# A change to a kernel

A Trainium2 kernel in raw Bass. Each change is traced through the code before it is run; then its result is given, and at the end why.

## The inputs

From the reference program:

~~~python
kernel_name = 'mk_xattn_ffn_d1_seqx_r4_ca4cc9'
~~~

The reference program's inputs, by name, type and shape:

~~~text
x: float32 [2, 512, 256]
ctx_1024: float32 [2, 1024, 256]
L0_xattn_W_Q: float32 [256, 256]
L0_xattn_b_Q: float32 [256]
L0_xattn_W_K: float32 [256, 256]
L0_xattn_b_K: float32 [256]
L0_xattn_W_V: float32 [256, 256]
L0_xattn_b_V: float32 [256]
L0_xattn_W_O: float32 [256, 256]
L0_xattn_b_O: float32 [256]
L0_ffn_router_w: float32 [8, 256]
L0_ffn_router_bias: float32 [8]
L0_ffn_sw1: float32 [256, 512]
L0_ffn_sw3: float32 [256, 512]
L0_ffn_sw2: float32 [512, 256]
L0_ffn_ew1: float32 [8, 256, 256]
L0_ffn_ew2: float32 [8, 256, 256]
~~~

## The kernel

This version passes the check below. Parts that the changes do not touch are left out, as marked.

~~~python
from contextlib import ExitStack
import concourse.bass as bass
from concourse import mybir
F32 = mybir.dt.float32
F32R = mybir.dt.float32r
BF16 = mybir.dt.bfloat16
I32 = mybir.dt.int32
ALU = mybir.AluOpType
ACT = mybir.ActivationFunctionType
AX = mybir.AxisListType
P = 128
B, S, T, D = 2, 512, 1024, 256
NH, DK = 16, 16
NE, HS = 8, 512
HT = HS // P
N = 512
KT = D // P
GH = 4
NG = B * NH // GH
HG = NH // GH
QT = S // P
KP = T // P // 2
UG = GH * KP
NU = NG * UG
H_FIRST = 9
LEAD = 22
TERMS = 3
HP = P // 2
RSTEP = HP // DK
BIAS_ROW = TERMS
ZERO_ROW = BIAS_ROW + 2 * RSTEP
DVE_ENDS = 6
WARM = 16
EPS = 1e-5
PARTS_RING = 6
SLOTS = 3
PR = 8
EARLY = NE
NTL = EARLY + NE + 9
XW = D + 1
XV = 8
NQ = (NTL + 1) // 2
SHARED = EARLY // 2
YR = 6
EW = 8
EXPERT = 2048
LOADS = ((0, 2), (2, 4), (4, EARLY), (8, 10), (10, 12), (12, 18), (18, NTL))
def xattn_ffn(nc, x, ctxT, wqT, wkT, wvT, woP, smalls, bias_rows, sw1, sw3, sw2, ew1, ew2, out):
# ... lines 49 to 55 left out
    NJ = len(jobs)
    kq_jobs = [j for j in jobs if j[0] in "KQ"]
    kq_of = {j: c for c, j in enumerate(kq_jobs)}
    def job_frees(i, upto):
        return sum(1 for n in range(upto) if n % 4 == i)
# ... lines 61 to 106 left out
    steps = [("stats", 0), ("rstd", 0), ("split", 0), ("split", 1), ("norm1", 0), ("split", 2), ("split", 3)]
# ... lines 108 to 127 left out
    steps += [("h", 0), ("norm", NG - 1), ("h_up", 0), ("h_lo", 0), ("h_part", 1, 0, 0), ("h_part", 1, 0, 1)]
    steps += [("h_part", 1, 1, 0), ("oproj", 1), ("h_part", 1, 1, 1), ("h", 1), ("h_part", 2, 0, 0), ("h_part", 2, 0, 1)]
    steps += [("stats2", 1, t) for t in range(4)] + [("var2", 1), ("h_part", 2, 1, 0), ("tx", 0), ("tx_lo", 0)]
    steps += [("h_part", 2, 1, 1), ("h", 2), ("h_up", 1), ("gelu_table",), ("th", 0), ("norm2", 1), ("tx", 1)]
    steps += [("tx_lo", 1), ("tt", 0), ("h_up", 2), ("xpose2", 1), ("th", 1), ("tt_lo", 0), ("tx", 2), ("h_lo", 1)]
    steps += [("exp_table",)] + [("logits", 1, t) for t in range(4)] + [("router", 1), ("silu_table",), ("ty", 0)]
    steps += [("tt", 1), ("h_part", 3, 0, 0), ("h_part", 3, 0, 1), ("h_part", 3, 1, 0), ("h_part", 3, 1, 1)]
    steps += [("choose", 1, 0), ("choose", 1, 1), ("tx_lo", 2), ("tt_lo", 1), ("rank", 1), ("h", 3), ("gelu_table",)]
    steps += [("th", 2), ("place", 1, 0), ("place", 1, 1), ("ty", 1), ("h_up", 3), ("tx", 3), ("tx_lo", 3), ("tt", 2)]
    steps += [("tt_lo", 2), ("silu_table",), ("h_mm", 4), ("h", 4), ("gelu_table",), ("h_lo", 2), ("h_lo", 3), ("th", 3)]
    steps += [("ty", 2), ("y", 0, 0), ("h_up", 4), ("y", 0, 1), ("experts", 1), ("tt", 3), ("add_y", 0, 0), ("tt_lo", 3)]
    steps += [("y", 0, 2), ("y", 0, 3), ("silu_table",), ("ty", 3), ("add_y", 0, 1), ("h_lo", 4), ("gates", 1)]
    steps += [("h_mm", 5), ("h", 5), ("h_up", 5), ("h_lo", 5), ("h_mm", 6), ("h", 6), ("tx", 4), ("gelu_table",), ("tx_lo", 4)]
    steps += [("h_up", 6), ("tx", 5), ("th", 4), ("tx_lo", 5), ("h_lo", 6)]
    for q in range(6, NQ + 3):
        for kind, r in (("tx", q), ("th", q - 1), ("tt", q - 2), ("ty", q - 3)):
            if SHARED <= r < NQ:
                steps.append((kind, r))
                if kind in ("tx", "tt"):
                    steps.append((kind + "_lo", r))
        if 0 <= q - NQ + 1 < 4:
            steps.append(("combine", 0, q - NQ + 1))
    steps.append(("silu_table",))
    steps += [("h_mm", 7), ("h", 7), ("h_up", 7), ("h_lo", 7)]
    steps += [("y_part", k) for k in range(HT)] + [("add_y", 1, 0), ("add_y", 1, 1)]
    steps += [("combine", 1, t) for t in range(4)]
    def tiles_of(q):
        return range(2 * q, min(2 * q + 2, NTL))
    def width(q):
        return D * len(tiles_of(q))
    ring_at = {}
    for st in steps:
        if st[0] == "unit" and st[2] is not None:
            ring_at[("max", st[2])] = len(ring_at)
        if st[0] in ("max", "xpose2", "rank") or st == ("negmax", 0) or st[0] == "h_mm":
            ring_at[("h", st[1]) if st[0] == "h_mm" else st] = len(ring_at)
        if st[0] == "oproj_part" and st[2:] == (0, 0):
            ring_at[("oproj", st[1])] = len(ring_at)
# ... lines 166 to 180 left out
    ALL_TILES = len(tile_at)
    def tiles_upto(n):
        return tile_at[("score", n, 1)] + 1
    NSW = 6
    NCH = NSW + 2 * NE
# ... lines 186 to 189 left out
    def chunk_src(c):
        if c < NSW:
            return sw_src[c]
        q = (c - NSW) // 2 % NE
        return (ew1, ew2)[(c - NSW) % 2][q].rearrange("(k p) n -> p k n", p=P)
    with ExitStack() as ctx:
        def sb(name, shape, dt):
            return ctx.enter_context(nc.sbuf_tensor(name, shape, dt))
        def sem(name):
            return ctx.enter_context(nc.semaphore(name))
        psum = ctx.enter_context(nc.psum_tensor("psum", [P, 8, N], F32))
        bank = [psum[:, i, :] for i in range(8)]
        acc = bank[3]
        x_sb = sb("x_sb", [P, 8, D], F32)
        EWT = sb("EWT", [P, 2 * NE, 1024], F32R)
        R1 = EWT[:, 0:8, :]
        SWH = sb("SWH", [P, NSW, 1024], F32R)
        WH = sb("WH", [P, 10, N], F32R)
        XT = sb("XT", [P, 8, N], F32R)
        PB = sb("PB", [P, PR, 2 * N], F32)
        VA = sb("VA", [P, B, 8, NH, DK + 1], F32)
        S2 = sb("S2", [P, 4, 1024], F32R)
        slots = [(t[:, i:i + 2, :], t[:, i + 2:i + 4, :]) for t, i in ((EWT, 12), (S2, 0), (EWT, 8))]
        QS = [q.rearrange("p a b -> p (a b)").rearrange("p (j t) -> p j t", j=GH) for q, _ in slots]
        KS = [k.rearrange("p a b -> p (a b)").rearrange("p (j t) -> p j t", j=GH) for _, k in slots]
        RAW = sb("RAW", [P, 2, N], F32)
        TMP = sb("TMP", [P, 3, N], F32)
        RU = sb("RU", [P, N], F32R)
# ... lines 218 to 256 left out
        WK, WQ, WV = 0, 1, 2
# ... lines 258 to 260 left out
        U = [TMP[:, 0, :], TMP[:, 1, :]]
        RC = TMP[:, 2, :]
# ... lines 263 to 272 left out
        def rows_of(lo, hi):
            return xgp[:, lo - XV:hi - XV] if XV <= lo < XV + 10 else xgv[:, lo % (XV + 10):(hi - 1) % (XV + 10) + 1]
        ys = [va[1][:, i * N:(i + 1) * N] for i in range(4)] + [TMP[:, i, :] for i in range(2)]
        hs = [RAW[:, i, :] for i in range(2)]
        xb = [[WH[:, 2 * i + u, :] for u in range(2)] for i in range(2)]
        hb = [[WH[:, 4 + 2 * i + u, :] for u in range(2)] for i in range(2)]
        yk = PB[:, 0:4, 0:N].rearrange("p t (k n) -> p t k n", k=2)
# ... lines 280 to 282 left out
        before = sb("before", [P, NE, NE], F32)
# ... lines 284 to 289 left out
        gk = kept[:, 0:16].rearrange("p (b k t) -> p b k t", b=B, k=2)
# ... lines 291 to 296 left out
        qs_d = [nc.dram_tensor(f"qs_d{m}", (B, 2, 2, DK, GH, N) if m == 0 else (B, 2, DK, 2, GH, N), F32,
                               kind="Internal").ap() for m in range(2)]
        xs_d = nc.dram_tensor("xs_d", (NTL * P, XW), F32, kind="Internal").ap()
        ys_d = nc.dram_tensor("ys_d", (NTL * P + 2 * B * S, D), F32, kind="Internal").ap()
        ks_d = [nc.dram_tensor(f"ks_d{m}", (B, 2, 2, 2, DK, GH, N) if m == 0 else (B, 2, 2, DK, 2, GH, N), F32,
# ... lines 302 to 364 left out
        both_ready = sem("both_ready")
        texp_ready = sem("texp_ready")
        pos_ready = sem("pos_ready")
        ids_ready = sem("ids_ready")
        blank_ready = sem("blank_ready")
        xs_filled = sem("xs_filled")
        x_copied = [sem(f"x_copied{b}") for b in range(B)]
        x_sorted = [sem(f"x_sorted{b}") for b in range(B)]
        xs_loaded = [sem(f"xs_loaded{i}") for i in range(len(LOADS))]
        ys_stored = [sem(f"ys_stored{i}") for i in range(YR)]
        yk_loaded = [sem(f"yk_loaded{i}") for i in range(4)]
        combined = sem("combined")
        sums_turned = sem("sums_turned")
        sums_spread = sem("sums_spread")
        sums_read = sem("sums_read")
        y_half = sem("y_half")
        x_turned = sem("x_turned")
        x_hi = sem("x_hi")
        x_lo = sem("x_lo")
        h_done = sem("h_done")
        gelu_done = sem("gelu_done")
        h_turned = sem("h_turned")
        h_hi = sem("h_hi")
        h_lo = sem("h_lo")
        y_done = sem("y_done")
        y_out = sem("y_out")
        block = ctx.enter_context(nc.Block())
        def ring_bank(st, i=0):
            return bank[4 + 2 * (ring_at[st] % 2) + i]
        def slot_empty(st):
            return ring_empty[ring_at[st] % 2]
        def freed(st):
            return ring_empty[ring_at[st] % 2], ring_at[st] // 2 + 1
        def h_bank(p, i):
            return bank[2 + i] if p == 1 else ring_bank(("h", p), i)
        def stack_count(g):
            return 16 * (3 * TERMS * (g // SLOTS + 1) + 2 * (g // SLOTS) + (2 if g % SLOTS else TERMS))
        def store_count(c):
            return 16 * (2 if kq_jobs[c][:3] == ("K", 1, 0) else 1)
        def ys_count(q):
            return 16 * sum(len(tiles_of(r)) for r in range(q + 1) if r % YR == q % YR)
        def kq_bias(kind, m):
            return bqk[:, m:m + 1] if kind == "Q" else bqk[:, 2 + m:3 + m]
        def wait_first_bias(eng):
            eng.wait_ge(*freed(("negmax", 0)))
            eng.wait_ge(stk_loaded[1], stack_count(1))
            eng.wait_ge(stk_loaded[2], 32)
        def bias_row(eng, g, r):
            c, row = r // 2, r % 2 * HP + BIAS_ROW + RSTEP * (r // 2)
            eng.dma_start(raw(QS[g % SLOTS][row:row + 1, :, :]), nrow[GH * c:GH * c + GH, :]).then_inc(bias_loaded[g % 2], 16)
        @block.sync
        def _(sp):
            xt = x.rearrange("(b p t) d -> p b t d", b=B, p=P)
            sp.dma_start(x_sb[:, 0:4, :], xt[:, 0]).then_inc(ld_x[0], 16)
            sp.dma_start(wraw[:, WK], wkT).then_inc(ld_w[WK], 16)
            sp.dma_start(PB[:, 0, :], ctxT[0]).then_inc(ld_ctx[0], 16)
# ... lines 421 to 423 left out
            sp.dma_start(wraw[:, WV], wvT).then_inc(ld_w[WV], 16)
            sp.dma_start(x_sb[:, 4:8, :], xt[:, 1]).then_inc(ld_x[1], 16)
            sp.dma_start(PB[:, 2:4, :], ctxT[2:4].rearrange("c p n -> p c n")).then_inc(ld_ctx[2], 16)
            def wait_parts(c):
                n = jobs.index(kq_jobs[c])
                sp.wait_ge(job_free[n % 4], n // 4 + 1)
                if c >= PARTS_RING:
                    sp.wait_ge(kq_lo, c - PARTS_RING + 1)
            def store_parts(c):
# ... lines 433 to 435 left out
                if m:
                    dst = ks_d[m][b, :, tb] if kind == "K" else qs_d[m][b]
                    sp.dma_start(dst.rearrange("c d l j t -> (d l j) c t"), src).then_inc(kq_stored[c], 16)
                elif b and kind == "Q":
                    sp.dma_start(qs_d[m][b].rearrange("c l d j t -> (l d j) c t"), src).then_inc(kq_stored[c], 16)
                else:
                    for l in range(1 - b, 2):
# ... lines 443 to 445 left out
            def fill_first_stack(c):
                kind, b, m, tb = kq_jobs[c]
                if c == 0:
                    sp.wait_ge(ks_init, 1)
                    sp.wait_ge(qs_init, 1)
                wait_parts(c)
                src = raw(parts[c])
                for half in ((tb,) if kind == "K" else range(2)):
                    for r, term in enumerate((0, 0, 1) if kind == "K" else (0, 1, 0)):
                        dst = (KS if kind == "K" else QS)[0][half * HP + r:(half + 1) * HP:RSTEP, :, :]
                        sp.dma_start(raw(dst), src[0:HP, term, :]).then_inc(stk_loaded[0], 16)
            def copy_const_rows(s):
                for stk in (KS, QS):
                    sp.dma_start(raw(stk[s][BIAS_ROW::RSTEP, :, :]), raw(stk[0][BIAS_ROW::RSTEP, :, :]))\
                        .then_inc(stk_loaded[s], 16)
# ... lines 461 to 481 left out
            def load_bias(g):
                if g:
                    sp.wait_ge(exp_done, tile_at[("negmax", g)] + 1)
                else:
                    wait_first_bias(sp)
                for r in range(4) if g else range(2):
                    bias_row(sp, g, r)
            def load_chunk(c):
                if c == 0:
                    for done in range(len(kq_jobs) - PARTS_RING, len(kq_jobs)):
                        sp.wait_ge(kq_stored[done], store_count(done))
                if c >= 2:
                    sp.wait_ge(w_split, c - 1)
                dst = RAW[:, c % 2, :]
                if c >= 4:
                    dst = dst.rearrange("p (k n) -> p k n", k=2)
                sp.dma_start(dst, chunk_src(c)).then_inc(wraw_loaded[c % 2], 16)
            for c in range(3):
                fill_first_stack(c)
# ... lines 501 to 511 left out
            def sums_out(g):
                sp.wait_ge(u_ready, g + 1)
                if g:
                    sp.wait_ge(su_recip, g)
                sp.dma_start(sums16[:, :], U[g % 2][DK::32, :]).then_inc(su_loaded, 16)
            def sums_in(g):
                sp.wait_ge(su_split, g + 1)
                if g:
                    done = ("sums", g - 1)
                    sp.wait_ge(*((scores_done, tile_at[done] + 1) if done in tile_at else (ring_full, ring_at[done] + 1)))
                for i in range(2):
                    sp.dma_start(raw(RU[DK + i::32, :]), raw(rsum_hl[:, i, :])).then_inc(ru_loaded, 16)
            def copy_x(b):
                sp.wait_ge(xn_ready, 12 + 4 * b)
                sp.wait_ge(pv_done, 4 * HG * KP * (b + 1))
                dst = xq[b].rearrange("p (t c) -> p t c", c=XW)
                sp.dma_start(dst[:, :, 0:D], xn[:, 4 * b:4 * b + 4, :]).then_inc(x_copied[b], 16)
            def fill_xs():
                sp.wait_ge(blank_ready, 1)
                src = blank.rearrange("p (o c) -> p o c", o=1).broadcast_to([P, NTL, XW])
                sp.dma_start(xs_d.rearrange("(n p) c -> p n c", p=P), src).then_inc(xs_filled, 16)
            def load_xs(i):
                lo, hi = LOADS[i]
                if lo == 0:
                    sp.wait_ge(xs_filled, 16)
                    sp.wait_ge(x_sorted[0], 16 * 2 * 4)
                if lo == EARLY:
                    sp.wait_ge(x_sorted[1], 16 * 2 * 4)
                if lo == XV + 10:
                    sp.wait_ge(x_lo, SHARED)
                sp.dma_start(rows_of(lo, hi), xs_d[lo * P:hi * P, :].rearrange("(n p) c -> p n c", p=P))\
                    .then_inc(xs_loaded[i], 16)
# ... lines 544 to 566 left out
            for b in range(B):
                last = NQ if b else SHARED + NE // 2
                for q in range(last - YR, last):
                    sp.wait_ge(ys_stored[q % YR], ys_count(q))
                if b:
                    sp.wait_ge(combined, 4)
                first = NTL * P + 2 * S * b
                src = ys_d[first:first + 2 * S, :].rearrange("(k p t) d -> p t k d", k=2, t=4)
                for t in range(4):
                    sp.dma_start(yk[:, t], src[:, t]).then_inc(yk_loaded[t], 16)
                for i in range(2):
                    sp.wait_ge(combined, 4 * b + 2 * i + 2)
                    t = 4 * b + 2 * i
                    sp.dma_start(ot[:, b, 2 * i:2 * i + 2, :], x_sb[:, t:t + 2, :]).then_inc(stored, 16)
            sp.wait_ge(stored, 64)
        @block.gpsimd
        def _(pool):
# ... lines 584 to 607 left out
            for e in range(NE):
                pool.memset(desc[:, e:e + 1], float(NE - e)).then_inc(consts, 1)
            def guess_rstd(n, ts):
                pool.wait_ge(var_ready, n)
                pool.tensor_tensor(rstd0[:, ts], ve[:, ts], mhalf[:, :], ALU.pow).then_inc(rstd_guess, 1)
            for st in steps:
                if st[0] == "rstd":
# ... lines 615 to 629 left out
            def negated_maxima(g):
                hi, lo = nhl[:, g % 2, :, 0, :], nhl[:, g % 2, :, 1, :]
                nv = negm[:, g % 2].rearrange("p j q -> p q j")
                pool.wait_ge(*freed(("max", UG * g + UG - 1)))
                if g == 2:
                    pool.wait_ge(ring_full, ring_at[("negmax", 0)] + 1)
                elif g > 2:
                    pool.wait_ge(scores_done, tile_at[("negmax", g - 2)] + 1)
                pool.tensor_scalar(hi, nv, 1.0, 1.0, ALU.mult, ALU.mult).then_inc(pool_chain, 1)
                splits_done[0] += 1
                pool.wait_ge(pool_chain, splits_done[0])
                pool.tensor_tensor(lo, nv, raw(hi), ALU.subtract).then_inc(negm_ready, 1)
# ... lines 642 to 653 left out
            for t in range(8):
                pool.tensor_tensor(x_sb[:, t, :], x_sb[:, t, :], bo_sb[:, :], ALU.add).then_inc(bo_added, 1)
            def split_chunk(c):
                pool.wait_ge(wraw_loaded[c % 2], 16 * (c // 2 + 1))
# ... lines 658 to 672 left out
            def split_reciprocals(g):
                pool.wait_ge(su_recip, g + 1)
                if g:
                    pool.wait_ge(ru_loaded, 32 * g)
                pool.tensor_scalar(rsum_hl[:, 0], rsum16[:, :], 1.0, 1.0, ALU.mult, ALU.mult).then_inc(pool_chain, 1)
                splits_done[0] += 1
                pool.wait_ge(pool_chain, splits_done[0])
                pool.tensor_tensor(rsum_hl[:, 1], rsum16[:, :], raw(rsum_hl[:, 0]), ALU.subtract)\
                    .then_inc(su_split, 1)
            def write_ids(dst, b, k):
                pool.tensor_copy(dst.rearrange("p (t c) -> p t c", c=XW)[:, :, D], ids[:, 2 * b + k]).then_inc(ids_ready, 1)
            col_i, step_i = column[:, :].bitcast(I32), steps128[:, :].bitcast(I32)
            pool.iota(col_i, pattern=[[1, P]], base=0, channel_multiplier=0).then_inc(order_consts, 1)
# ... lines 686 to 731 left out
            def sort_x(b):
                pool.wait_ge(pos_ready, b + 1)
                pool.wait_ge(xs_filled, 16)
                pool.wait_ge(ids_ready, 2 * b + 2)
                for k, rows_k in enumerate((xnf[:, 4 * b * XW:4 * (b + 1) * XW], xq[b])):
                    if k:
                        pool.wait_ge(x_copied[b], 16)
                    for t in range(4):
                        at = pos[:, b, 4 * k + t:4 * k + t + 1]
                        pool.indirect_dma_start(xs_d, bass.IndirectOffsetOnAxis(at, 0),
                                                rows_k[:, t * XW:(t + 1) * XW], None).then_inc(x_sorted[b], 16)
            def scatter_y(q):
                pool.wait_ge(y_out, q + 1)
                for j, i in enumerate(tiles_of(q)):
                    pool.indirect_dma_start(ys_d, bass.IndirectOffsetOnAxis(sidx[:, i:i + 1], 0),
                                            ys[q % YR][:, j * D:(j + 1) * D], None).then_inc(ys_stored[q % YR], 16)
            sort_x(0)
            pool.wait_ge(pv_done, 4 * NG * KP)
            write_ids(xq[1], 1, 1)
            guess_rstd(4, slice(4, 8))
            pool.wait_ge(xn_ready, 16)
            write_ids(xnf[:, 4 * XW:], 1, 0)
            sort_x(1)
            for q in range(NQ):
                scatter_y(q)
        @block.scalar
        def _(act):
            def split_high(i):
                it = splits[i]
                if it[0] == "w":
                    act.wait_ge(ld_w[it[1]], 16)
                    act.activation(w_hl[it[1]][0], wraw[:, it[1]], ACT.Copy).then_inc(split_hi, 1)
                else:
                    act.wait_ge(ld_ctx[it[2] if it[1] == 0 else 2], 16)
                    c = 2 * it[1] + it[2]
                    act.activation(R1[:, c, :], PB[:, c, :], ACT.Copy).then_inc(split_hi, 1)
            def job(n):
                kind, b, m, tb = jobs[n]
                if kind == "T":
                    act.wait_ge(jobs_done, n + 1)
                    act.activation(xt_hl[0][:, m, b, :], bank[n % 4][:, :], ACT.Copy).then_inc(xt_hi, 1)
                if kind == "V":
                    act.wait_ge(jobs_done, n + 1)
# ... lines 775 to 809 left out
            def hidden(p):
                tb, k = pairs[p]
                if p == 1:
                    act.wait_ge(h_full, 1)
                else:
                    act.wait_ge(ring_full, ring_at[("h", p)] + 1)
                if p == 0:
                    act.wait_ge(pv_done, 4 * (NU // 4 - 1))
                e = HT * tb + k
                if e >= 4:
                    act.wait_ge(ht_ready, e - 3)
                act.activation(PB[:, e % 4, N:], h_bank(p, 0), ACT.Silu).then_inc(g_ready, 1)
            def group(kind, q):
                w = width(q)
                if kind == "tx":
                    act.wait_ge(x_turned, q + 1)
                    if q >= 2:
                        act.wait_ge(h_done, q - 1)
                    act.activation(xb[q % 2][0][:, 0:w], bank[0][:, 0:w], ACT.Copy).then_inc(x_hi, 1)
                elif kind == "th":
                    act.wait_ge(h_done, q + 1)
                    if q >= 2:
                        act.wait_ge(h_turned, q - 1)
                    act.activation(hs[q % 2][:, 0:w], bank[1][:, 0:w], ACT.Gelu).then_inc(gelu_done, 1)
                elif kind == "tt":
                    act.wait_ge(h_turned, q + 1)
                    if q >= 2:
                        act.wait_ge(y_done, q - 1)
                    act.activation(hb[q % 2][0][:, 0:w], bank[2][:, 0:w], ACT.Copy).then_inc(h_hi, 1)
                else:
                    act.wait_ge(y_done, q + 1)
                    if q >= YR:
                        act.wait_ge(ys_stored[q % YR], ys_count(q - YR))
                    act.activation(ys[q % YR][:, 0:w], bank[3][:, 0:w], ACT.Copy).then_inc(y_out, 1)
            tables = {"exp_table": ACT.Exp, "gelu_table": ACT.Gelu, "silu_table": ACT.Silu}
            warmed = iter(range(12))
            def load_table(kind):
                i = next(warmed)
                act.activation(table_out[:, i:i + 1], exp_in[:, :], tables[kind])
            act.wait_ge(exp_zero, 1)
            load_table("exp_table")
            act.wait_ge(one_sum, 1)
            act.activation(KS[0][:, :, :].rearrange("p j t -> p (j t)"), one_col[:, 0:1].broadcast_to([P, GH * N]),
                           ACT.Copy).then_inc(ks_init, 1)
            for st in steps:
                if st[0] == "split":
# ... lines 856 to 860 left out
                elif st[0] == "evac" and st[1] < DVE_ENDS:
# ... lines 862 to 865 left out
                    elif g == 0:
                        act.wait_ge(acc_zero, 1)
                        act.wait_ge(kq_lo, len(kq_jobs) - PARTS_RING)
                    act.activation(U[g % 2], acc, ACT.Copy).then_inc(u_ready, 1)
                elif st[0] == "norm" and st[1] < DVE_ENDS:
                    g = st[1]
# ... lines 872 to 874 left out
                    if g == HG:
                        act.wait_ge(ring_full, ring_at[("oproj", 0)] + 1)
                    act.activation(ao[g % HG][0], RC, ACT.Copy).then_inc(a_hi, 1)
                elif st[0] == "sums" and st[1] < DVE_ENDS:
                    g = st[1]
                    act.wait_ge(scores_done, tile_at[st] + 1)
                    if g:
                        act.wait_ge(a_lo, g)
                    act.activation(RC, bank[tile_at[st] % 3], ACT.Copy).then_inc(exp_done, 1)
                elif st[0] == "negmax":
                    g = st[1]
                    if g == 0:
                        act.wait_ge(ring_full, ring_at[st] + 1)
                        act.activation(nrow, ring_bank(st)[0:2 * GH, :], ACT.Copy).then_inc(slot_empty(st), 1)
                        wait_first_bias(act)
                        for r in range(2, 4):
# ... lines 891 to 894 left out
                    act.wait_ge(bias_loaded[(g - 1) % 2], 64 * ((g - 1) // 2 + 1))
                    act.activation(nrow, bank[t % 3][0:2 * GH, :], ACT.Copy).then_inc(exp_done, 1)
                elif st[0] == "xpose2":
                    b = st[1]
                    act.wait_ge(ring_full, ring_at[st] + 1)
                    for i in range(2):
                        act.activation(xt_hl[0][:, i, b, :], ring_bank(st, i), ACT.Copy).then_inc(t2_hi, 1)
                elif st[0] == "router":
                    b = st[1]
# ... lines 904 to 913 left out
        def _(dve):
            chain = [0]
            def link(ins):
                chain[0] += 1
                ins.then_inc(dve_chain, 1)
                dve.wait_ge(dve_chain, chain[0])
            def variances(b):
                ts = slice(4 * b, 4 * b + 4)
                for t in range(4 * b, 4 * b + 4):
                    last = dve.bn_aggr(mv[:, t, :], stats[:, t, :])
                link(last)
                dve.tensor_scalar(ve[:, ts], mv[:, ts, 1], EPS, None, ALU.add).then_inc(var_ready, 1)
            def refine_rstd(n, ts):
                dve.wait_ge(rstd_guess, n)
                link(dve.tensor_tensor(nt1[:, ts], rstd0[:, ts], rstd0[:, ts], ALU.mult))
                link(dve.tensor_tensor(nt2[:, ts], nt1[:, ts], ve[:, ts], ALU.mult))
                link(dve.tensor_scalar(nt1[:, ts], nt2[:, ts], -0.5, 1.5, ALU.mult, ALU.add))
                link(dve.tensor_tensor(rstd[:, ts], rstd0[:, ts], nt1[:, ts], ALU.mult))
            def normalise(t):
                dve.tensor_scalar(xn[:, t, :], x_sb[:, t, :], mv[:, t, 0:1], rstd[:, t:t + 1],
                                  ALU.subtract, ALU.mult).then_inc(xn_ready, 1)
            def split_low(i):
                it = splits[i]
                if it[0] == "w":
                    dve.wait_ge(split_hi, i + 1)
                    dve.tensor_tensor(w_hl[it[1]][1], wraw[:, it[1]], raw(w_hl[it[1]][0]), ALU.subtract)\
                        .then_inc(w_lo, 1)
                else:
                    c = it[2]
                    dve.wait_ge(split_hi, i + 1)
                    dve.tensor_tensor(R1[:, 4 + c, :], PB[:, c, :], raw(R1[:, c, :]), ALU.subtract)\
                       .then_inc(ctx_lo[0], 1)
# ... lines 946 to 959 left out
            def per_token(b, i):
                return rs[:, i, 4 * b:4 * b + 4].rearrange("p (t o) -> p t o", o=1)
            def route(st):
# ... lines 963 to 970 left out
                src = ring_bank(st)
                dve.tensor_copy(lg, src[:, 0:4 * NE].rearrange("p (t e) -> p t e", e=NE)).then_inc(rt_logits, 1)
                dve.wait_ge(rt_logits, b + 1)
                dve.tensor_copy(rs[:, 0, 0:1], lg[:, 0, 0:1]).then_inc(slot_empty(st), 1)
# ... lines 975 to 984 left out
                def first_max(oh):
                    link(dve.tensor_reduce(per_token(b, 0), sel_, AX.X, ALU.max))
                    link(dve.tensor_tensor(eq, sel_, bc(per_token(b, 0)), ALU.is_equal))
                    link(dve.tensor_tensor(w_, eq, bc(dsv), ALU.mult))
                    link(dve.tensor_reduce(per_token(b, 1), w_, AX.X, ALU.max))
                    link(dve.tensor_tensor(oh, w_, bc(per_token(b, 1)), ALU.is_equal))
# ... lines 991 to 1015 left out
            def chosen(b):
                return work[b][:, 6 * 4 * NE:8 * 4 * NE].rearrange("p (k n) -> p k n", k=2)
            def twice(v):
                return v.rearrange("p (o n) -> p o n", o=1).broadcast_to([P, 2, v.shape[1]])
# ... lines 1020 to 1036 left out
            def add_y(tb, half):
# ... lines 1038 to 1045 left out
                if half:
                    last.then_inc(slot_empty(("y", tb)), 1)
                    dve.wait_ge(*freed(("y", tb)))
                else:
# ... lines 1050 to 1052 left out
            def cube(b, lo, a, n):
                return work[b][:, lo:lo + a * n].rearrange("p (a n) -> p a n", n=n)
            def spots(b):
                w = work[b]
                return [w[:, 320 + NE * i:328 + NE * i] for i in range(3)]
            def totals(b):
                ring_wait(("rank", b))
                rk = work[b][:, 344:384]
                dve.tensor_copy(rk, ring_bank(("rank", b))[:, 0:40]).then_inc(slot_empty(("rank", b)), 1)
                dve.wait_ge(*freed(("rank", b)))
                return rk[:, 32:40], rk[:, 0:32].rearrange("p (t e) -> p t e", e=NE)
            def tiles_in(b, count, op):
                tiles, first, ends = spots(b)
                link(dve.tensor_tensor(cube(b, 384, NE, 4), last1(count, 4), mid1(steps128[:, :], NE), op))
                link(dve.tensor_reduce(tiles, cube(b, 384, NE, 4), AX.X, ALU.add))
                link(dve.tensor_tensor(cube(b, 416, NE, NE), before[:, :, :], mid1(tiles, NE), ALU.mult))
                link(dve.tensor_reduce(first, cube(b, 416, NE, NE), AX.X, ALU.add))
            def positions(b):
                link(dve.tensor_tensor(cube(b, 0, 2, 4 * NE), chosen(b), twice(work[b][:, 480:512]), ALU.mult))
                link(dve.tensor_reduce(tiles_f(b), cube(b, 0, 8, NE), AX.X, ALU.add))
                dve.tensor_copy(pos[:, b, :], tiles_f(b)).then_inc(pos_ready, 1)
# ... lines 1074 to 1126 left out
                    link(dve.tensor_tensor(ends, first, tiles, ALU.add))
                link(dve.tensor_tensor(passed, numbers, mid1(ends, n), ALU.is_ge))
                if not b:
                    tile, here = w[:, 544:552], cube(0, 672, n, NE)
                    link(dve.tensor_tensor(here, numbers, mid1(tile, n), ALU.is_equal))
                    link(dve.tensor_tensor(here, here, mid1(desc[:, :], n), ALU.mult))
                    link(dve.tensor_tensor(passed, passed, here, ALU.subtract))
                link(dve.tensor_reduce(over, passed, AX.X, ALU.add))
                dve.tensor_scalar(texp[:, lo:lo + n], over, float(NE - 1), float(EXPERT), ALU.min, ALU.mult)\
                   .then_inc(texp_ready, 1)
            def tiles_f(b):
                return work[b][:, 96:104]
            def combine(b, t):
                dve.wait_ge(yk_loaded[t], 16 * (b + 1))
                dst = x_sb[:, 4 * b + t, :]
                for k in range(2):
                    last = dve.scalar_tensor_tensor(out=dst, in0=yk[:, t, k], scalar=gk[:, b, k, t:t + 1], in1=dst,
                                                    op0=ALU.mult, op1=ALU.add)
                    if k == 0:
                        link(last)
                last.then_inc(combined, 1)
            def group(kind, q):
                w = width(q)
                if kind == "tx_lo":
                    dve.wait_ge(x_hi, q + 1)
                    i, last = tiles_of(q)[0], tiles_of(q)[-1] + 1
                    dve.tensor_tensor(sidx[:, i:last], rows_of(i, last)[:, :, D], spare[:, i:last], ALU.max)
                    hi, lo = xb[q % 2]
                    dve.tensor_tensor(lo[:, 0:w], bank[0][:, 0:w], raw(hi[:, 0:w]), ALU.subtract).then_inc(x_lo, 1)
                else:
                    dve.wait_ge(h_hi, q + 1)
                    hi, lo = hb[q % 2]
                    dve.tensor_tensor(lo[:, 0:w], bank[2][:, 0:w], raw(hi[:, 0:w]), ALU.subtract).then_inc(h_lo, 1)
            def ring_wait(st):
                dve.wait_ge(ring_full, ring_at[st] + 1)
            def maxima(m):
                g, r = m // UG, m % UG
                if r == 0 and g >= 2:
                    dve.wait_ge(negm_ready, g - 1)
                ring_wait(("max", m))
                k0 = 4 + 2 * (ring_at[("max", m)] % 2)
                dve.tensor_reduce(negm[:, g % 2, r // QT, r % QT:r % QT + 1],
                                  psum[:, k0:k0 + 2, :].rearrange("p a n -> p (a n)"), AX.X, ALU.max, negate=True)\
                   .then_inc(slot_empty(("max", m)), 1)
            def xt_low(i, b, src):
                dve.wait_ge(t2_hi, 2 * b + i + 1)
                return dve.tensor_tensor(xt_hl[1][:, i, b, :], src, raw(xt_hl[0][:, i, b, :]), ALU.subtract)
# ... lines 1174 to 1176 left out
            for st in steps:
# ... lines 1178 to 1258 left out
                elif st[0] == "oproj":
# ... lines 1260 to 1262 left out
                    for i in range(2):
# ... lines 1264 to 1266 left out
                        last = dve.tensor_tensor(dst, src, dst, ALU.add)
                    last.then_inc(slot_empty(st), 1)
                elif st[0] in ("h_up", "h_lo"):
                    hidden(*st)
# ... lines 1271 to 1285 left out
        def _(pe):
            def product(dst, a_hl, b_hl, first=True, last=True):
                for i, (u, v) in enumerate(((0, 0), (0, 1), (1, 0))):
                    r = pe.matmul(dst, a_hl[u], b_hl[v], start=first and i == 0, stop=last and i == 2)
                return r
# ... lines 1291 to 1323 left out
            def hidden_part(p, i, kt):
                tb, k = pairs[p]
                w, c0 = SWH[:, 2 * i + kt, :], k * P
                return product(h_bank(p, i), [w[:, u * N + c0:u * N + c0 + P] for u in range(2)],
                               [v[:, kt, tb, :] for v in xt_hl], kt == 0, kt == KT - 1)
            def ring_wait(st):
                if ring_at[st] >= 2:
                    pe.wait_ge(slot_empty(st), ring_at[st] // 2)
            def tile_wait(t):
                if t < 3:
                    pe.wait_ge(job_free[t], job_frees(t, NJ))
                else:
                    pe.wait_ge(exp_done, t - 2)
            def score(n, i):
                g, r = n // UG, n % UG
                kp, j, s = r // GH, r % GH, g % SLOTS
                t = tile_at[("score", n, i)]
                tile_wait(t)
                rows = slice(i * HP, (i + 1) * HP)
                pe.matmul(bank[t % 3], KS[s][rows, j, kp * P:(kp + 1) * P], QS[s][rows, j, :],
                          start=True, stop=True).then_inc(scores_done, 1)
            def maxima(m, half):
                g, r = m // UG, m % UG
                s, j, qt = g % SLOTS, r // QT, r % QT
                rows = slice(half * HP, (half + 1) * HP)
                return pe.matmul(ring_bank(("max", m), half), QS[s][rows, j, qt * P:(qt + 1) * P],
                                 KS[s][rows, j, :], start=True, stop=True)
            def stack_wait(g):
                pe.wait_ge(stk_loaded[g % SLOTS], stack_count(g))
            expert_at = {}
            def weights(i, w, kt):
                if EARLY <= i < EARLY + NE:
                    at = (i - EARLY) * EXPERT + w * 2 * N + kt * D
                    return [EWf[:, at + u * N:at + u * N + D] for u in range(2)]
                at = expert_at[i] + w * 2 * N + kt * D
                return [EWf[:, bass.ds(at + u * N, D)] for u in range(2)]
            def load_experts(q):
                ts = tiles_of(q)
                if EARLY <= ts[0] < EARLY + NE:
                    return
                lo = ts[0] if ts[0] < EARLY else ts[0] - NE
                expert_at.update(zip(ts, nc.values_load_multi_w_load_instructions(
                    texp[0:1, lo:lo + len(ts)], engines=[mybir.EngineType.PE], min_val=0, max_val=EXPERT * (NE - 1),
                    skip_runtime_bounds_check_because="a count of at most NE - 1 times EXPERT")[1]))
            def group(kind, q):
                ts = tiles_of(q)
                if kind == "tx":
                    if q == 0:
                        pe.wait_ge(texp_ready, 1)
                    if ts[0] == EARLY + NE:
                        pe.wait_ge(texp_ready, 2)
                    load_experts(q)
                    for i, (lo, hi) in enumerate(LOADS):
                        if lo == ts[0]:
                            pe.wait_ge(xs_loaded[i], 16)
                    if q == 0:
                        pe.wait_ge(sums_read, 1)
                    else:
                        pe.wait_ge(x_lo, q)
                    for j, i in enumerate(ts):
                        for kt in range(KT):
                            c0 = j * D + kt * P
                            r = pe.transpose(bank[0][:, c0:c0 + P], rows_of(i, i + 1)[:, 0, kt * P:(kt + 1) * P], ident[:, :])
                    r.then_inc(x_turned, 1)
                elif kind == "th":
                    pe.wait_ge(x_lo, q + 1)
                    if q == 0:
                        pe.wait_ge(w_split, NCH)
                    else:
                        pe.wait_ge(gelu_done, q)
                    for j, i in enumerate(ts):
                        for kt in range(KT):
                            c0 = j * D + kt * P
                            r = product(bank[1][:, j * D:(j + 1) * D], [x[:, c0:c0 + P] for x in xb[q % 2]],
                                        weights(i, 0, kt), kt == 0, kt == KT - 1)
                    r.then_inc(h_done, 1)
                elif kind == "tt":
                    pe.wait_ge(gelu_done, q + 1)
                    if q == 0:
                        pe.wait_ge(h_free, 1)
                    else:
                        pe.wait_ge(h_lo, q)
                    for c in range(2 * len(ts)):
                        r = pe.transpose(bank[2][:, c * P:(c + 1) * P], hs[q % 2][:, c * P:(c + 1) * P], ident[:, :])
                    r.then_inc(h_turned, 1)
                else:
                    pe.wait_ge(h_lo, q + 1)
                    if q:
                        pe.wait_ge(y_out, q)
                    for j, i in enumerate(ts):
                        for kt in range(KT):
                            c0 = j * D + kt * P
                            r = product(bank[3][:, j * D:(j + 1) * D], [h[:, c0:c0 + P] for h in hb[q % 2]],
                                        weights(i, 1, kt), kt == 0, kt == KT - 1)
                    r.then_inc(y_done, 1)
            pe.wait_ge(consts, 2)
            pe.wait_ge(ru_zero, 1)
            for _ in range(WARM):
                pe.matmul(bank[3], identb[:, :], RU[:, :].bitcast(BF16)[:, 0:N], start=True, stop=True)
            for st in steps:
                if st[0] == "job":
                    job(st[1])
                elif st[0] == "unit":
                    n, m = st[1:]
                    if n % UG == 0:
                        g = n // UG
                        pe.wait_ge(bias_loaded[g % 2], 64 * (g // 2 + 1))
# ... lines 1431 to 1447 left out
                elif st[0] == "negmax":
# ... lines 1449 to 1457 left out
                    for qt in range(QT):
                        last = pe.matmul(o[0:2 * GH, qt * P:(qt + 1) * P],
                                         nhl[:, g % 2, qt].rearrange("p c j -> p (c j)"), identr[:, :],
                                         start=True, stop=True)
                    last.then_inc(turned, 1)
                elif st[0] == "pv":
                    q, kk, ch = st[1:]
# ... lines 1465 to 1474 left out
                    for j in range(GH):
                        last = pe.matmul(acc[32 * j:32 * j + DK + 1, cols], VA[:, b, kp + KP * kk, GH * hg + j, :],
                                         PB[:, (4 * q + j) % PR, kk * N:(kk + 1) * N][:, cols],
                                         start=(kp == kk == ch == 0), stop=(kp == KP - 1 and kk == ch == 1))
                    last.then_inc(pv_done, 1)
                elif st[0] == "sums":
                    g = st[1]
# ... lines 1482 to 1501 left out
                elif st[0] in ("oproj_part", "oproj"):
# ... lines 1503 to 1513 left out
                    if st[0] == "oproj":
                        last.then_inc(ring_full, 1)
                elif st[0] == "xpose2":
                    b = st[1]
# ... lines 1518 to 1543 left out
                elif st[0] == "h_part":
# ... lines 1545 to 1554 left out
                    if (i, kt) == (1, 1):
                        last.then_inc(h_full if p == 1 else ring_full, 1)
                elif st[0] == "y":
                    tb, t = st[1:]
# ... lines 1559 to 1598 left out
def raw(ap):
    return ap.bitcast(F32)
_OUTS = [((1024, 256), 'float32')]
def kernel(**inputs):
# ... lines 1603 to 1608 left out
    def by_d(v):
        w = v.reshape(-1, 2, 2, GH, DK)
        halves = w[:, 0].transpose(0, 1, 3, 2), w[:, 1].transpose(0, 3, 1, 2)
        return _np.concatenate([h.reshape(-1, P) for h in halves], axis=1).reshape(v.shape)
    def by_partition(v):
        return v.reshape(KT, P, -1).transpose(1, 0, 2).reshape(P, -1)
    def padded(v):
        rows = v.reshape(HG, GH, DK, -1).transpose(1, 2, 0, 3)
        out = _np.zeros((GH, 32, HG, v.shape[-1]), v.dtype)
        out[:, :DK] = rows
        return out.reshape(P, HG, -1)
# ... lines 1620 to 1634 left out
    for name, v in data.items():
        v = _np.ascontiguousarray(v)
        arrays[f"in_{name}_dram"] = v
        args.append(nc.dram_tensor(f"in_{name}_dram", v.shape, _mybir.dt.from_np(v.dtype), kind="ExternalInput").ap())
    args.append(nc.dram_tensor("out_0_dram", (B * S, D), F32, kind="ExternalOutput").ap())
# ... lines 1640 to 1643 left out
~~~

## The check

Each version is built for the chip and then run in the instruction-level simulator with its race detector on. The run must end, and the outputs must be finite and agree with the reference within bounds. A version can fail by a data race, a semaphore race, a deadlock, NaN or inf, wrong values, a read of memory that it has not written, or a refusal by the build. The simulator fills memory that was never written with NaN and refuses most reads of bytes that still belong to an earlier tile. The race detector takes semaphore waits and drains, with what follows from them, as order. Queue order serves between TensorE's matmuls and transposes, except in the row-tile case below; on another engine it does not order a compute instruction's write after an earlier compute instruction's read, whatever the distance. It also counts as data races, when nothing orders them, two engines on one PSUM bank and 32-partition quadrant, reads included; two matmuls from different row tiles of one tiling mode into one bank and quadrant; and two Pool instructions in which different Q7 cores both read or both write the same 16 partitions, the cores being counted from each operand's start partition. A wait on an engine's compute instruction covers its earlier compute instructions. Most reads of SBUF or PSUM bytes last written under another tensor's name are refused, padding included.

## Change 1, to the kernel above

~~~diff
--- before.py
+++ after.py
@@ -137,20 +137,21 @@
     steps += [("tt_lo", 2), ("silu_table",), ("h_mm", 4), ("h", 4), ("gelu_table",), ("h_lo", 2), ("h_lo", 3), ("th", 3)]
     steps += [("ty", 2), ("y", 0, 0), ("h_up", 4), ("y", 0, 1), ("experts", 1), ("tt", 3), ("add_y", 0, 0), ("tt_lo", 3)]
     steps += [("y", 0, 2), ("y", 0, 3), ("silu_table",), ("ty", 3), ("add_y", 0, 1), ("h_lo", 4), ("gates", 1)]
-    steps += [("h_mm", 5), ("h", 5), ("h_up", 5), ("h_lo", 5), ("h_mm", 6), ("h", 6), ("tx", 4), ("gelu_table",), ("tx_lo", 4)]
-    steps += [("h_up", 6), ("tx", 5), ("th", 4), ("tx_lo", 5), ("h_lo", 6)]
-    for q in range(6, NQ + 3):
+    steps += [("h_mm", 5), ("h", 5), ("h_up", 5), ("h_lo", 5), ("h_part", 6, 0, 0)]
+    steps += [("h_part", 6, 0, 1), ("tx", 4), ("tx_lo", 4), ("h_part", 6, 1, 0), ("h_part", 6, 1, 1), ("h", 6), ("tx", 5)]
+    steps += [("gelu_table",), ("th", 4), ("h_up", 6), ("tx_lo", 5), ("h_lo", 6)]
+    for q in range(6, NQ):
         for kind, r in (("tx", q), ("th", q - 1), ("tt", q - 2), ("ty", q - 3)):
             if SHARED <= r < NQ:
                 steps.append((kind, r))
                 if kind in ("tx", "tt"):
                     steps.append((kind + "_lo", r))
-        if 0 <= q - NQ + 1 < 4:
-            steps.append(("combine", 0, q - NQ + 1))
-    steps.append(("silu_table",))
-    steps += [("h_mm", 7), ("h", 7), ("h_up", 7), ("h_lo", 7)]
+    steps += [("th", NQ - 1), ("tt", NQ - 2), ("tt_lo", NQ - 2), ("ty", NQ - 3), ("tt", NQ - 1), ("tt_lo", NQ - 1)]
+    steps += [("h_part", 7, 0, 0), ("ty", NQ - 2), ("h_part", 7, 0, 1), ("ty", NQ - 1), ("silu_table",)]
+    steps += [("combine", 0, 0), ("combine", 0, 1), ("h_part", 7, 1, 0), ("h_part", 7, 1, 1)]
+    steps += [("h", 7), ("h_up", 7), ("h_lo", 7)]
     steps += [("y_part", k) for k in range(HT)] + [("add_y", 1, 0), ("add_y", 1, 1)]
-    steps += [("combine", 1, t) for t in range(4)]
+    steps += [("combine", 1, 0), ("combine", 1, 1)]
     def tiles_of(q):
         return range(2 * q, min(2 * q + 2, NTL))
     def width(q):
@@ -374,6 +375,7 @@
         ys_stored = [sem(f"ys_stored{i}") for i in range(YR)]
         yk_loaded = [sem(f"yk_loaded{i}") for i in range(4)]
         combined = sem("combined")
+        first_added = sem("first_added")
         sums_turned = sem("sums_turned")
         sums_spread = sem("sums_spread")
         sums_read = sem("sums_read")
@@ -401,6 +403,8 @@
             return 16 * (3 * TERMS * (g // SLOTS + 1) + 2 * (g // SLOTS) + (2 if g % SLOTS else TERMS))
         def store_count(c):
             return 16 * (2 if kq_jobs[c][:3] == ("K", 1, 0) else 1)
+        def y_count(q, j):
+            return q + 1 if q < NQ - 2 else NQ - 1 + j if q == NQ - 2 else NQ + 1
         def ys_count(q):
             return 16 * sum(len(tiles_of(r)) for r in range(q + 1) if r % YR == q % YR)
         def kq_bias(kind, m):
@@ -741,8 +745,8 @@
                         pool.indirect_dma_start(xs_d, bass.IndirectOffsetOnAxis(at, 0),
                                                 rows_k[:, t * XW:(t + 1) * XW], None).then_inc(x_sorted[b], 16)
             def scatter_y(q):
-                pool.wait_ge(y_out, q + 1)
                 for j, i in enumerate(tiles_of(q)):
+                    pool.wait_ge(y_out, y_count(q, j))
                     pool.indirect_dma_start(ys_d, bass.IndirectOffsetOnAxis(sidx[:, i:i + 1], 0),
                                             ys[q % YR][:, j * D:(j + 1) * D], None).then_inc(ys_stored[q % YR], 16)
             sort_x(0)
@@ -837,10 +841,11 @@
                         act.wait_ge(y_done, q - 1)
                     act.activation(hb[q % 2][0][:, 0:w], bank[2][:, 0:w], ACT.Copy).then_inc(h_hi, 1)
                 else:
-                    act.wait_ge(y_done, q + 1)
                     if q >= YR:
                         act.wait_ge(ys_stored[q % YR], ys_count(q - YR))
-                    act.activation(ys[q % YR][:, 0:w], bank[3][:, 0:w], ACT.Copy).then_inc(y_out, 1)
+                    for j, cols in enumerate((slice(0, D), slice(D, w)) if q == NQ - 2 else (slice(0, w),)):
+                        act.wait_ge(y_done, y_count(q, j))
+                        act.activation(ys[q % YR][:, cols], bank[3][:, cols], ACT.Copy).then_inc(y_out, 1)
             tables = {"exp_table": ACT.Exp, "gelu_table": ACT.Gelu, "silu_table": ACT.Silu}
             warmed = iter(range(12))
             def load_table(kind):
@@ -1136,15 +1141,16 @@
                    .then_inc(texp_ready, 1)
             def tiles_f(b):
                 return work[b][:, 96:104]
-            def combine(b, t):
-                dve.wait_ge(yk_loaded[t], 16 * (b + 1))
-                dst = x_sb[:, 4 * b + t, :]
+            def combine(b, i):
                 for k in range(2):
-                    last = dve.scalar_tensor_tensor(out=dst, in0=yk[:, t, k], scalar=gk[:, b, k, t:t + 1], in1=dst,
-                                                    op0=ALU.mult, op1=ALU.add)
-                    if k == 0:
-                        link(last)
-                last.then_inc(combined, 1)
+                    for t in range(2 * i, 2 * i + 2):
+                        if k:
+                            dve.wait_ge(first_added, 4 * b + t + 1)
+                        else:
+                            dve.wait_ge(yk_loaded[t], 16 * (b + 1))
+                        dst = x_sb[:, 4 * b + t, :]
+                        dve.scalar_tensor_tensor(out=dst, in0=yk[:, t, k], scalar=gk[:, b, k, t:t + 1], in1=dst,
+                                                 op0=ALU.mult, op1=ALU.add).then_inc(combined if k else first_added, 1)
             def group(kind, q):
                 w = width(q)
                 if kind == "tx_lo":
@@ -1409,13 +1415,14 @@
                 else:
                     pe.wait_ge(h_lo, q + 1)
                     if q:
-                        pe.wait_ge(y_out, q)
+                        pe.wait_ge(y_out, y_count(q - 1, 1))
                     for j, i in enumerate(ts):
                         for kt in range(KT):
                             c0 = j * D + kt * P
                             r = product(bank[3][:, j * D:(j + 1) * D], [h[:, c0:c0 + P] for h in hb[q % 2]],
                                         weights(i, 1, kt), kt == 0, kt == KT - 1)
-                    r.then_inc(y_done, 1)
+                        if q == NQ - 2 or i == ts[-1]:
+                            r.then_inc(y_done, 1)
             pe.wait_ge(consts, 2)
             pe.wait_ge(ru_zero, 1)
             for _ in range(WARM):
~~~

### Trace

1. The diff, hunk by hunk.
   - Steps: `h_mm` 6 and 7 become `h_part` groups. `tx` 4 and 5 and `th` 4 are reordered around pair 6. The loop stops at `NQ` and a hand-written tail follows. `combine` becomes one step per pair of tiles.
   - A new semaphore, `first_added`, is added.
   - A new function, `y_count(q, j)`, is added.
   - `scatter_y`: the `y_out` wait moves into the tile loop.
   - Scalar `ty`: for q == NQ-2 the copy out of `bank[3]` becomes two column copies, each with its own wait on `y_done` and its own increment of `y_out`.
   - Vector `combine(b, i)`: two tiles are interleaved, and `link` gives way to `first_added`.
   - TensorE `ty`: the wait becomes `y_count(q - 1, 1)`, and `y_done` is raised per tile at q == NQ-2.

2. Schedule numbers. NTL = 8 + 8 + 9 = 25, NQ = 13 and SHARED = 4. q = 11 holds tiles 22 and 23, and q = 12 holds only tile 24. With `range(6, NQ)`, q = 6 gives tx6, th5, tt4, with ty3 dropped by `SHARED <= r`. A middle trip, q = 9, gives tx9, th8, tt7, ty6. q = 12 gives tx12, th11, tt10, ty9. The tail gives th12, tt11, ty10, tt12, ty11, ty12. Every remaining stage appears once and in rising q, and each `tt` has its `_lo`.

3. Does the reordering around pair 6 cross any engines? TensorE runs half of pair 6, tx4, the other half, tx5, then th4. ScalarE runs tx4, the Silu of pair 6, tx5, the Gelu table, then th4. VectorE runs tx_lo4, h_up6, tx_lo5, h_lo6. tx5 on TensorE needs `x_lo` >= 5, which tx_lo4 raises once x_hi reaches 5. th4 needs `x_lo` >= 5 and `gelu_done` >= 4. Each producer stands earlier on its own queue, so no cycle shows. The ring position for an `h_part` pair and the body of `h_part` lie in omitted lines (166 to 180 and 1545 to 1554). Pairs 2 and 3 already use that form, but the unseen lines decide it, so nothing is claimed.

4. Do the counts agree with `y_count`? `y_done` rises by 1 for q = 0 to 10, reaching 11. It becomes 12 after tile 22, 13 after tile 23 and 14 after tile 24. `y_count` gives 11 at q = 10, then 12 and 13 at q = 11, and 14 at q = 12. `y_out` has the same totals, because ScalarE increments once per copy. At q = 11 the Pool waits for 12 and scatters columns 0 to 255, then waits for 13 and scatters the rest. At q = 12 it waits for 14. TensorE's ty12 waits for `y_out` >= 13, meaning both halves are copied. ScalarE's tt12 waits for `y_done` >= q - 1 = 11, which is ty10, the last earlier reader of `hb[0]`. The counts hold.

5. Can `ty` of q = 11 deadlock? TensorE waits for `y_out` >= 11, then runs both tiles with no wait between them. ScalarE waits for 12 and then 13. Before that it waits for `ys_stored[5]` at `ys_count(5)`, which is independent of this group. Both waits can be met.

6. What orders ScalarE's first copy against TensorE's second tile at q = 11? The writer is `product(bank[3][:, j * D:(j + 1) * D], ...)`. With D = 256 and N = 512, j = 0 writes fp32 columns 0 to 255 and j = 1 writes 256 to 511. Together they are 2048 bytes, all of bank 3, on all 128 partitions. The reader is `act.activation(ys[q % YR][:, cols], bank[3][:, cols], ACT.Copy)`, whose first trip has `cols` = 0:256 after `y_done` >= 12.

7. `y_done` becomes 12 at the sixth matmul of tile 22. TensorE then goes straight on to six matmuls for tile 23, two `kt` trips of three products. Its only wait was `y_out` >= 11, before tile 22. Nothing makes tile 23's matmuls wait for the first copy, which raises `y_out` to 12. Nothing makes the copy wait for tile 23 either, since 13 is awaited only before the second copy. Queue order does not reach across engines.

8. Do disjoint columns save it? The Trainium skill's PSUM page says that two engines on one bank and 32-partition quadrant at once collide even at disjoint columns, a TensorE write against a ScalarE read included, and the hardware does not arbitrate. The check counts exactly that pairing. Here all four quadrants are shared. In the previous code one wait for q + 1 covered both tiles before the single copy, and TensorE waited for that copy before its next write. The split removes this separation.

9. Does the start flag of tile 23 damage tile 22? Tile 23's first product has `start` true and clears the written-bits of bank 3 but not its data. Tile 22's accumulation has finished, so its values stay. The fault is the collision, not accumulation.

10. `combine`. For b = 0, i = 0 the k = 0 additions raise `first_added` to 1 and 2, and the k = 1 additions wait for 1 and 2. For i = 1 they wait for 3 and 4. For b = 1 the waits run 5 to 8. The single VectorE queue raises the semaphore in that order, so each second addition sees the first one's `x_sb` tile. `combined` reaches 2, 4, 6 and 8, matching sync's `4 * b + 2 * i + 2`. Sync's wait for 4 before reloading `yk` comes after all four k = 1 reads, and those follow the k = 0 reads of each tile. This hunk is sound.

11. Does moving `combine(0, ...)` block anything? It needs `yk_loaded`, which waits for `ys_stored` of q = 2 to 7, all scattered well before the tail. VectorE reaches it after tt_lo12, and ty11 and ty12 need no later VectorE work. `add_y` is partly unseen and is left aside.

12. Weighing. The counts and printed waits show no cycle, and the values would be finite and right in an ordered run. What remains is ScalarE reading `bank[3][:, 0:256]` at q = 11 while TensorE may be writing `bank[3][:, 256:512]`, with no wait in either direction. It is unordered on every schedule, and the detector treats one bank and quadrant as one place. The forecast is a data race on PSUM bank 3 in the split `ty` of NQ - 2.

Verdict before the run: it fails with a data race (chance of passing: 4 in 100).

### Result

The version failed with a data race.

~~~text
PsumBankConflict: PSUM bank conflict (core 0): Activation READ(psum) and the earlier PE WRITE(psum) both use PSUM bank 3, partitions 0-31, and nothing orders them: the earlier instruction is PE instruction #1988 and engine Activation is only synchronized with PE instructions through #1982.
Prior Instruction I-6217 :  PE Matmult out=[dt.float32@psum_set+1792:[[4096, 128], [1, 256]]] in=[dt.float32r@EWT_set:R[PE_tmp_6207][[16384, 128], [1, 256]], dt.float32r@WH_set+3968:[[5120, 128], [1, 128]]] start_tensor_calc=False stop_tensor_calc=True tile_size=(128, 128) tile_position=(0, 0)  update:S[y_done]++1
Current Instruction I-1846 : ACT Activation wait:S[y_done]>=12 out=[dt.float32@TMP_set+512:[[1536, 128], [1, 256]]] in=[dt.float32@psum_set+1536:[[4096, 128], [1, 256]], 0, 1, 0] func=ActivationFunctionType.Copy  update:S[y_out]++1
~~~

## Trying a fix

Steps 6 to 8 found this: PE #1988, the `y_done` matmul at PSUM 1792, is tile 23's sixth; ACT's read at 1536 waits only for `y_done` >= 12, hence #1982. TensorE must await `y_out` >= 12 before tile 23; this needs no other bank.

~~~diff
--- before.py
+++ after.py
@@ -1418,4 +1418,6 @@
                         pe.wait_ge(y_out, y_count(q - 1, 1))
                     for j, i in enumerate(ts):
+                        if q == NQ - 2 and j:
+                            pe.wait_ge(y_out, y_count(q, 0))
                         for kt in range(KT):
                             c0 = j * D + kt * P
~~~

`y_count(11, 0)` is 12, the total that the first copy raises, so tile 23's writes follow that read, and the second copy still waits for `y_done` >= 13. The first copy needs only tile 22 and an older scatter, so the added wait closes no cycle; tile 22 is still copied and scattered separately. The main risk is a second fault in the left-out `h_part`, ring or `y_part` lines, whose order the change moved. Chance of passing: 85 in 100.

The patched version passed the check.

The run bears out the cause and the forecast; the patched version was not run on a chip. The patch cures the fault, but gives up the overlap of the first copy with tile 23's matmuls; tile 22's early copy and scatter stay. "TensorE must await `y_out` >= 12" is too strong: tile 23 could go to `bank[0]` after `x_lo` >= NQ, with its copy reading there, if no left-out line uses that bank then. The forecast's risk rested on left-out lines.

## Why change 1 failed

The rule that decides, in the check and on the Trainium skill's PSUM page, is that two engines may not be unordered on one bank and quadrant, disjoint columns included. Before the change, one copy after both tiles, awaited before the next write, kept them apart. A run on the chip would go wrong whenever the two accesses overlap: the page reports error 1004 and mostly wrong data for colliding reads.

The trace in hindsight. The forecast was right, and by the real cause, which steps 6 to 8 decided. One sentence of step 7 is inexact: `y_out` >= 11 was not TensorE's only wait, since `pe.wait_ge(h_lo, q + 1)` also stands before tile 22. That wait comes before both tiles and does not order tile 23 against the copy, so the conclusion stands. The failing run shows the collision as the first failure. The patched version leaves the reordered steps of step 3 and the new `combine` of step 10 as they were, and its pass supports them, though no run tested either alone. Step 3 left the ring table and `h_part` open as left-out lines, and step 11 set `add_y` aside. The patched run showed no second fault.

To carry over. When one PSUM evacuation is split so that copying starts before the other half is written, check whether both halves share a bank and quadrant: disjoint columns do not separate two engines' accesses there, reads included, so a wait must order them or the halves must lie in different banks or quadrants.
